# A change to a kernel

A Trainium2 kernel in raw Bass. Each change is traced through the code before it is run; then its result is given, and at the end why.

## The inputs

From the reference program:

~~~python
kernel_name = 'mk_flamingo_gated_d1_seqx_r2_8a8de3'
~~~

The reference program's inputs, by name, type and shape:

~~~text
x: float32 [8, 224, 2048]
ctx_1024: float32 [8, 750, 512]
mask_SxS2_ff0: float32 [224, 750]
g_xattn: float32 [1]
g_ffn: float32 [1]
L0_ffn_Wq: float32 [64, 2048]
L0_ffn_Wr: float32 [48, 64]
L0_ffn_aux_keys: float32 [512, 64]
L0_ffn_aux_values: float32 [512, 2048]
L0_ffn_Wvd: float32 [128, 2048]
L0_ffn_Wvu: float32 [2048, 128]
L0_ffn_Wu1: float32 [512, 2048]
L0_ffn_bu1: float32 [512]
L0_ffn_Wu2: float32 [1, 512]
L0_ffn_bu2: float32 [1]
L0_ffn_gate_w1: float32 []
L0_ffn_gate_bias: float32 []
L0_ffn_log_rel: float32 [512]
~~~

## The kernel

This version passes the check below. Parts that the changes do not touch are left out, as marked.

~~~python
from contextlib import ExitStack
import concourse.bass as bass
from concourse import mybir
ALU = mybir.AluOpType
ACT = mybir.ActivationFunctionType
AX = mybir.AxisListType
F32 = mybir.dt.float32
BF16 = mybir.dt.bfloat16
BATCH, SEQ, HID = 8, 224, 2048
CTX, CDIM = 750, 512
HEADS, KV = 32, 8
REP = HEADS // KV
D = HID // HEADS
GW = REP * D
TOP = 128
REST = SEQ - TOP
QUAD = TOP // REP
NB = REST // QUAD
NCH = 6
CW = 768
LAST = CTX - 5 * 128
MAIN = 512
MID = CTX - MAIN
GROUPS = BATCH * KV
PAIRS = GROUPS // 2
UNITS = REP + NB
NU = GROUPS * UNITS
EPS = 1e-5
BOT, RDIM, NSLOT, TOPK, VB, F1 = 64, 48, 512, 8, 128, HID // 4
KC = HID // 128
ROWS = BATCH * SEQ
TILES = ROWS // 128
B_TILES = TILES - BATCH
TAU_LOW, TAU_HIGH, EARLY_EXIT = 0.5, 2.0, 0.05
STAGE_SLOTS = 3
LATE_STATS = {1: (4, 5), 2: (6, 7), 3: (8, 9), 4: (10, 11), 5: (12, 13)}
EARLY = 3
EARLY_AT = GROUPS - 1 - 4 * EARLY
LOG_STEP = 6
Z_HALVED = 5
WVU_PIECES = range(4, 8)
FINISH = {8: (0, 1), 9: (2, 3), 10: (4, 5), 11: (6, 7), 12: (8, 9), 13: (10,), 14: (11, 12, 13)}
GATES = (range(0, 7), range(7, 9), range(9, 10), range(10, 11), range(11, 12), range(12, 13))
ONE_EXP_CAP = 80.0
EULER = 2.718281828459045
RING = 3
QUARTERED = 4
def high(ap):
    return ap.bitcast(BF16)[..., 1::2]
def chunk_rows(c):
    return LAST if c == NCH - 1 else 128
def evac_on_dve(n):
    return False
def evacs_before(n, on_dve):
    whole, part = divmod(n, UNITS)
    return sum(whole + (1 if m < part else 0) for m in range(UNITS) if evac_on_dve(m) == on_dve)
def flamingo_block(nc, x_top, x_rest, k_t, v_rows, mask, g_x, av_t, wvd_t, w1_t, wq_t, wr, wr_rows_in, keys_t, log_rel, rel, b1, w2, wvu_t,
                   scalars, spill, out):
    with ExitStack() as ctx:
        def sb(name, shape, dt=F32):
            return ctx.enter_context(nc.sbuf_tensor(name, shape, dt))
        def pb(name, shape):
            return ctx.enter_context(nc.psum_tensor(name, shape, F32))
        def sem(name):
            return ctx.enter_context(nc.semaphore(name))
        ident = sb("ident", [128, 128])
        ones = sb("ones", [128, 128])
        tanh_gx = sb("tanh_gx", [128, 1])
# ... lines 69 to 71 left out
        mv_rest = sb("mv_rest", [QUAD, NB, 2])
        quad = sb("quad", [128, 128])
        own_mv = sb("own_mv", [128, NB, 2])
        own_dev = sb("own_dev", [128, NB])
        own_sq = sb("own_sq", [128, NB])
        own_sum = sb("own_sum", [128, NB])
        ln_mv = sb("ln_mv", [128, 1 + NB, 2])
        ln_ve = sb("ln_ve", [128, 1 + NB])
        ln_half = sb("ln_half", [128, 1 + NB])
# ... lines 81 to 113 left out
        KEEP = BATCH * HID + KC * F1 + KC * F1 // 2 + 2 * KC * BOT + 2 * NSLOT
        SHARED = 23368
        arena = sb("arena", [128, KEEP + SHARED])
        used = {"keep": 0, "attention": KEEP, "ffn": KEEP}
        def carve(phase, shape, dt=F32):
# ... lines 119 to 131 left out
            elif len(shape) == 5:
                ap = ap.rearrange("p (a b c d) -> p a b c d", a=shape[1], b=shape[2], c=shape[3])
            return ap
        xa = carve("keep", [128, BATCH, HID])
        w1_raw = carve("keep", [128, KC, F1])
# ... lines 137 to 144 left out
        wvu_lo = arena[:, wq_at:wq_at + HID // 2].bitcast(BF16)
        mask_sb = carve("attention", [128, 1 + NB, CTX])
        s_sb = carve("attention", [128, RING, CW])
        p_sb = carve("attention", [128, RING, CW])
        p_lo = carve("attention", [128, RING, CW], BF16)
        xn_top = carve("attention", [128, 2, 2 * GW])
        xn_rest = carve("attention", [128, NB, KV * D])
        k_raw = carve("attention", [128, 2, CTX])
        k_lo = carve("attention", [128, 2, CTX], BF16)
        v_raw = carve("attention", [128, 2, NCH, D])
        v_hi = carve("attention", [128, 2, NCH, D + 1], BF16)
        v_lo = carve("attention", [128, 2, NCH, D], BF16)
        q_t = carve("attention", [128, 2, 2, UNITS, 128], BF16)
        xb = carve("attention", [128, 3, NB, KV * D])
# ... lines 159 to 165 left out
        wvd_stage = slots[:, :, 2 * NSLOT:2 * NSLOT + 2 * VB].rearrange("p s (k n) -> p s k n", k=2)
        v2_lo = keys_raw[:, 0:2 * VB].bitcast(BF16).rearrange("p (m n) -> p m n", m=4)
        w_lo = keys_raw[:, 2 * VB:4 * VB].bitcast(BF16).rearrange("p (m n) -> p m n", m=4)
        v2 = carve("ffn", [128, 4, VB])
        b1_rows = carve("ffn", [128, F1])
        w2_rows = carve("ffn", [128, F1])
        w_rows = carve("ffn", [128, NSLOT])
        w_t = carve("ffn", [128, 4, 128])
        z_cat = carve("ffn", [128, TILES, 2, 128], BF16)
        v2_hi = carve("ffn", [128, 4, VB], BF16)
        carve("ffn", [128, 8])
        q_aug = carve("ffn", [128, 128])
        q_cat = carve("ffn", [128, 128], BF16)
        rel_rows = carve("ffn", [128, NSLOT])
        q_tmp = carve("ffn", [128, BOT])
        q_rows = carve("ffn", [128, BOT])
        g_rows = carve("ffn", [128, F1])
        wvu = carve("ffn", [128, HID])
        psum = pb("psum", [128, 8, 512])
        flat_ps = psum[:, :, :].rearrange("p b n -> p (b n)")
        mix_ps = psum[:, 6:8, :]
        def score_at(n):
            return 0 if n % 2 == 0 else 2 * 512 - MID
        def score_cols(n, main):
            if n % 2 == 0:
                return slice(0, MAIN) if main else slice(MAIN, CTX)
            return slice(MID, CTX) if main else slice(0, MID)
        def turned_at(n):
            return 3 * 512 + n % 2 * CW
        def main_chunks(n):
            return range(0, 4) if n % 2 == 0 else range(2, NCH)
        def mid_chunks(n):
            return range(4, NCH) if n % 2 == 0 else range(0, 2)
        consts_set = sem("consts_set")
        ident_ready = sem("ident_ready")
        pads_zero = sem("pads_zero")
        v_ones_set = sem("v_ones_set")
        gx_loaded = sem("gx_loaded")
        gx_tanh = sem("gx_tanh")
        mask_loaded = sem("mask_loaded")
        mask_rest_loaded = sem("mask_rest_loaded")
        quad_set = sem("quad_set")
        own_merged = sem("own_merged")
        own_averaged = sem("own_averaged")
        own_step = sem("own_step")
        own_spread = sem("own_spread")
        rest_joined = sem("rest_joined")
        rest_widened = sem("rest_widened")
        top_loaded = [sem(f"top_loaded{b}") for b in range(BATCH)]
        rest_loaded = [sem(f"rest_loaded{i}") for i in range(3)]
        top_summed = sem("top_summed")
        rest_summed = sem("rest_summed")
        rest_gathered = sem("rest_gathered")
        rest_merged = sem("rest_merged")
# ... lines 220 to 238 left out
        scored = sem("scored")
        maxed = sem("maxed")
        exped = sem("exped")
        turned = sem("turned")
        evac_a = sem("evac_a")
        evac_v = sem("evac_v")
        p_split = sem("p_split")
        valued = sem("valued")
# ... lines 247 to 319 left out
        def place(k):
            window, m = divmod(k, UNITS)
            return window, m
        def turned_slot(n):
            u, m = n // UNITS % 2, n % UNITS
            if m < REP:
                return m % 2, (0 if u == 0 else 5) + m // 2
            return u, 2 + (m - REP)
        def turn_range(window):
            return range(0, 4) if window % 2 == 0 else range(4, 7)
        FIRST_TURNS = (range(0, 2), range(2, 5), range(5, 7))
        FIRST_BANK = (1, 0, 1)
        def queries_before(pair):
            return 4 * pair + 2 if pair else 0
        def evac_wait(eng, n):
            if evac_on_dve(n):
                eng.wait_ge(evac_v, evacs_before(n + 1, True))
            else:
                eng.wait_ge(evac_a, evacs_before(n + 1, False))
        def rows_of(t):
            return xa[:, t, :] if t < BATCH else x2b[:, t - BATCH, :]
        def finish_part(t, i):
            tiles = FINISH.get(t, ())
            if len(tiles) == 1:
                return (tiles[0], i // 2) if i % 2 == 0 else None
            return (tiles[i // 4], i % 4) if tiles else None
        ORDER = [u for t in sorted(FINISH) for u in FINISH[t]]
        def parts_before(u, n):
            return 4 * ORDER.index(u) + n
        TAIL = FINISH[TILES]
        TAIL_SEQ = (7, 0, 1, 3, 4, 5, 2, 7, 0, 1, 3, 4)
        TAIL_BANKS = {(u, n): TAIL_SEQ[4 * i + n] for i, u in enumerate(TAIL) for n in range(4)}
        def tail_user(u, n):
            at = 4 * TAIL.index(u) + n
            users = [k for k in range(at) if TAIL_SEQ[k] == TAIL_SEQ[at]]
            return users[-1] if users else None
        def aux_ps(u, n):
            return psum[:, TAIL_BANKS.get((u, n), 7), :]
        FIRST = -2 * UNITS
        TO_CLOSE = 2
        @block.sync
        def _(sp):
            def load_rest(b):
                sp.dma_start(xb[:, b % 3], x_rest[b]).then_inc(rest_loaded[b % 3], 16)
            def load_top(b):
                sp.dma_start(xa[:, b, :], x_top[b]).then_inc(top_loaded[b], 16)
            def load_k(g):
                for part in range(2):
                    sp.dma_start(k_raw[D * part:D * part + D, g % 2, :], k_t[g]).then_inc(k_loaded[g % 2], 16)
            def load_v(g):
                sp.dma_start(v_raw[:, g % 2], v_rows[g].rearrange("p (c d) -> p c d", c=NCH)).then_inc(v_loaded[g % 2], 16)
            def gather_rest(b):
                sp.wait_ge(rest_summed, b + 1)
                for r in range(REP):
                    sp.dma_start(gathered[:, :, r, :], stats_rest[QUAD * r:QUAD * r + QUAD]).then_inc(rest_gathered, 16)
            def spread_rest(b):
                sp.wait_ge(rest_merged, b)
                for r in range(REP):
                    sp.dma_start(ln_mv[QUAD * r:QUAD * r + QUAD, 1:1 + NB, :], mv_rest[:]).then_inc(rest_spread, 16)
            def spill_rest(b):
                sp.wait_ge(x_added, KV * (b + 1))
                for r in range(REP):
                    for j in range(NB):
                        at = b * REST + j * QUAD
                        sp.dma_start(spill[at:at + QUAD].rearrange("i (g r d) -> i g r d", g=KV, r=REP)[:, :, r, :],
                                     xb[QUAD * r:QUAD * r + QUAD, b % 3, j].rearrange("i (g d) -> i g d", g=KV)).then_inc(spilled[b % 3], 16)
# ... lines 386 to 421 left out
            def load_piece(i):
                slot = i % STAGE_SLOTS
                sp.dma_start(av_stage[:, slot], av_t[i]).then_inc(v2_loaded[slot], 16)
                sp.dma_start(wvd_stage[:, slot], wvd_t[i]).then_inc(v2_loaded[slot], 16)
# ... lines 426 to 452 left out
        def _(pool):
            pool.memset(ident[:, :], 0.0).then_inc(consts_set, 1)
            pool.wait_ge(consts_set, 1)
            pool.affine_select(out=ident[:, :], in_=ident[:, :], compare_op=ALU.not_equal, fill=1.0,
# ... lines 457 to 464 left out
            pool.wait_ge(consts_set, 2)
            pool.memset(quad[:, :], 0.0).then_inc(quad_set, 1)
            for q in range(REP):
                pool.wait_ge(quad_set, q + 1)
# ... lines 469 to 471 left out
            def root(i, cols):
                if i == 0:
                    pool.wait_ge(top_merged, 1)
                elif i == 1:
                    pool.wait_ge(rest_joined, 1)
                else:
                    pool.wait_ge(rest_spread, 16 * REP * (i - 1))
                    pool.wait_ge(top_merged, i)
                pool.tensor_scalar(ln_ve[:, cols], ln_mv[:, cols, 1], EPS, float(D), ALU.add, ALU.mult).then_inc(ln_ve_done, 1)
            def factors(i, cols):
                pool.wait_ge(ln_ve_done, i + 1)
# ... lines 483 to 490 left out
                pool.wait_ge(ln_scale_done, 2 * i + 1)
                pool.tensor_tensor(ln_neg[:, cols], ln_mv[:, cols, 0], ln_scale[:, cols], ALU.mult).then_inc(ln_scale_done, 1)
                pool.wait_ge(ln_scale_done, 2 * i + 2)
                pool.tensor_tensor(ln_bias[:, cols], ln_neg[:, cols], ln_minus[:, cols], ALU.mult).then_inc(ln_done, 1)
            def split_k(g):
                pool.wait_ge(k_loaded[g % 2], 32 * (g // 2 + 1))
                if g >= 2:
                    pool.wait_ge(scored, UNITS * (g - 1))
                pool.tensor_tensor(k_lo[:, g % 2, :], k_raw[:, g % 2, :], high(k_raw[:, g % 2, :]),
                                   ALU.subtract).then_inc(k_split, 1)
            steps = [0]
            def small(ins):
                steps[0] += 1
                ins.then_inc(small_step, 1)
                pool.wait_ge(small_step, steps[0])
            def root2(first, last):
                cols = slice(first, last)
                pool.wait_ge(mv2_done, last)
                small(pool.tensor_tensor(ga[:, cols], mv_all[:, cols, 1], eps_col[:, cols], ALU.add))
                pool.tensor_tensor(rstd_all[:, cols], ga[:, cols], half_col[:, cols], ALU.pow).then_inc(rstd2_done, last - first)
            whole = slice(0, 1 + NB)
            top_col, rest_cols = slice(0, 1), slice(1, 1 + NB)
# ... lines 513 to 522 left out
            for k in range(FIRST, NU):
                window, m = place(k)
                n = k + 2
                if 0 <= n < NU:
                    evac_wait(pool, n)
                    pool.tensor_tensor(p_lo[:, n % RING, :], p_sb[:, n % RING, :], high(p_sb[:, n % RING, :]),
                                       ALU.subtract).then_inc(p_split, 1)
# ... lines 530 to 560 left out
            def split_w(t):
                pool.wait_ge(w_t_ready, t + 1)
                if t > Z_HALVED:
                    pool.wait_ge(z_summed, t)
                pool.tensor_tensor(w_lo, w_t, high(w_t), ALU.subtract).then_inc(w_split, 1)
# ... lines 566 to 594 left out
            def sigmoid(cols):
                small(pool.tensor_scalar(gb[:, cols], ga[:, cols], ONE_EXP_CAP, None, ALU.min))
                small(pool.tensor_tensor(ga[:, cols], euler[:, cols], gb[:, cols], ALU.pow))
                small(pool.tensor_scalar(gb[:, cols], ga[:, cols], 1.0, None, ALU.add))
                small(pool.tensor_tensor(ga[:, cols], gb[:, cols], minus_one[:, cols], ALU.pow))
# ... lines 600 to 621 left out
            def column(i):
                return last_col[:, i:i + 1]
            pool.wait_ge(weighed, TILES)
            small(pool.tensor_tensor(ga[:, u:u + 1], wsum_all[:, u:u + 1], one, ALU.pow))
# ... lines 626 to 639 left out
        def _(act):
# ... lines 641 to 643 left out
            def norm_top(pair):
                b, at = pair // 4, pair % 4 * 2 * GW
                act.wait_ge(ln_done, b + 2 if b else 1)
                act.activation(xn_top[:, pair % 2, :], xa[:, b, at:at + 2 * GW], ACT.Identity, bias=ln_bias[:, 0:1],
                               scale=ln_scale[:, 0:1]).then_inc(top_normed, 1)
            def norm_rest(b, j):
                act.wait_ge(ln_done, b + 2)
                act.activation(xn_rest[:, j, :], xb[:, b % 3, j, :], ACT.Identity, bias=ln_bias[:, 1 + j:2 + j],
                               scale=ln_scale[:, 1 + j:2 + j]).then_inc(rest_normed, 1)
            def round_h(t, j):
                act.wait_ge(h_turned, 4 * t + j + 1)
                if t >= 1:
                    act.wait_ge(w1_quarter, 4 * (t - 1) + j + 1)
                act.activation(h_hi[:, j], psum[:, j % 2, :].rearrange("p (k n) -> p k n", k=4), ACT.Copy).then_inc(h_hi_done, 1)
            def round_q(bank, pair, half, turns, count):
                act.wait_ge(q_turned, count)
                act.activation(q_t[D * half:D * half + D, pair % 2, half, turns[0]:turns[-1] + 1, :],
                               mix_ps[D * half:D * half + D, bank, 0:128 * len(turns)].rearrange("p (t n) -> p t n", n=128),
                               ACT.Copy).then_inc(q_hi_done, 1)
            def round_first(i):
                for half in range(2):
                    round_q(FIRST_BANK[i], 0, half, FIRST_TURNS[i], i + 1)
            norm_top(0)
            round_first(0)
            for k in range(FIRST, NU):
                window, m = place(k)
                n = k + 2
                if 0 <= n < NU and not evac_on_dve(n):
                    act.wait_ge(turned, n + 1)
                    act.activation(p_sb[:, n % RING, :], flat_ps[:, turned_at(n):turned_at(n) + CW], ACT.Copy).then_inc(evac_a, 1)
                n = k + 4
                if 0 <= n < NU:
                    act.wait_ge(maxed, n + 1)
                    act.activation(s_sb[:, n % RING, 0:CTX], s_sb[:, n % RING, 0:CTX], ACT.Exp, bias=neg_max[:, n % 4, :],
                                   scale=-1.0).then_inc(exped, 1)
                g = window + 1
                if m == 0 and 0 <= g < GROUPS:
                    act.wait_ge(v_loaded[g % 2], 16 * (g // 2 + 1))
                    if g >= 2:
                        act.wait_ge(valued, UNITS * (g - 1))
                    else:
                        act.wait_ge(v_ones_set, 1)
                    act.activation(v_hi[:, g % 2, :, 0:D], v_raw[:, g % 2], ACT.Copy).then_inc(v_hi_done, 1)
                pair = window // 2 + 1
                if m == 4 and 1 <= pair < PAIRS:
                    act.wait_ge(q_turned, window + 4)
                if k in (-3, -2):
                    round_first(k + 4)
                later = (window - 3) // KV + 1
                if m == 6 and window >= 1:
                    if window % KV in (1, 2):
# ... lines 695 to 701 left out
                if window == 2 and m == 2:
                    act.wait_ge(small_loaded, 80)
                    act.activation(tanh_gf[:, :], scal[:, 0:1], ACT.Tanh).then_inc(gf_tanh, 1)
                    act.activation(keys_hi[:, :], keys_raw, ACT.Copy, scale=float(BOT) ** -0.5).then_inc(keys_hi_done, 1)
                if window == 3 and m == 2:
                    act.wait_ge(weights_loaded, 16)
                    act.activation(wq_cat[:, :, 0:BOT], wq_raw, ACT.Copy).then_inc(wq_hi_done, 1)
                if k in (NU - 4, NU - 3):
                    round_h(0, k - (NU - 4))
            def base(u):
                act.wait_ge(base_ready, 1)
                act.activation(rows_of(u), rows_of(u), ACT.Identity, bias=base_bias[:, u:u + 1],
                               scale=base_scale[:, u:u + 1]).then_inc(base_done, 1)
            def query_lo(t):
                act.wait_ge(query_quarter, 4 * t + 4)
                if t >= 1:
                    act.wait_ge(q_joined, t)
                act.activation(q_tmp, psum[:, 3, BOT:2 * BOT], ACT.Copy).then_inc(q_half, 1)
            def store_quarter(u, n):
                act.wait_ge(y_added, parts_before(u, n + 1))
                act.dma_start(out[u, :, 512 * n:512 * n + 512], rows_of(u)[:, 512 * n:512 * n + 512]).then_inc(out_stored, 16)
            def query_hi(t):
                act.wait_ge(q_ready, t + 1)
                if t >= 1:
                    act.wait_ge(routed, t)
                act.activation(q_cat[0:BOT, :], q_aug[0:BOT, :], ACT.Copy).then_inc(q_cat_hi, 1)
            def gelu(t):
                act.wait_ge(preact_done, t + 1)
                act.activation(g_rows, g_rows, ACT.Gelu_apprx_tanh).then_inc(gelu_done, 1)
            def weigh(t):
                act.wait_ge(selected, t + 1)
                act.activation(w_rows, w_rows, ACT.Exp, bias=neg_top[:, :], scale=-1.0, accum_out=wsum_all[:, t:t + 1]).then_inc(weighed, 1)
            def copy_w(t):
                act.wait_ge(w_turned, t + 1)
                act.activation(w_t, psum[:, 6, :].rearrange("p (m n) -> p m n", m=4), ACT.Copy).then_inc(w_t_ready, 1)
            def round_z(t):
                act.wait_ge(z_summed, t + 1)
                act.activation(z_cat[:, t, 0, :], psum[:, 6, 0:128], ACT.Copy).then_inc(z_ready, 1)
            round_h(0, 2)
            round_h(0, 3)
            act.wait_ge(rk_summed, 1)
            act.wait_ge(spilled[(BATCH - 3) % 3], 16 * REP * NB * ((BATCH - 3) // 3 + 1))
            act.activation(g_rows[0:RDIM, :], psum[0:RDIM, 5, :], ACT.Copy, scale=float(RDIM) ** -0.5).then_inc(rk_ready, 1)
            round_h(1, 0)
            act.wait_ge(route_summed, 1)
            act.activation(rk_aug[0:BOT, :], psum[0:BOT, 4, :], ACT.Copy).then_inc(tables_ready, 1)
            round_h(1, 1)
            round_h(1, 2)
            query_lo(0)
            query_hi(0)
            for t in range(1, TILES):
                if t + 1 <= TILES:
                    round_h(t, 3)
                if t == 1:
                    act.wait_ge(v2_piece, KC // 2)
                    act.activation(v2, psum[:, 6, :].rearrange("p (m n) -> p m n", m=4), ACT.Copy).then_inc(v2_ready, 1)
                if t == 1:
                    weigh(0)
# ... lines 760 to 793 left out
        def _(pe):
            pe.wait_ge(ident_ready, 1)
            def turn_first(i):
                pe.wait_ge(top_normed, 1)
                if i == 1:
                    pe.wait_ge(rest_first, NB)
                if i == 2:
                    pe.wait_ge(q_split, 2)
                turn_rows(0, FIRST_TURNS[i], FIRST_BANK[i])
            def turn_q(window):
                pair = window // 2 + 1
                if pair == 1:
                    pe.wait_ge(top_second, 1)
                else:
                    pe.wait_ge(top_normed, pair)
                if pair >= 4:
                    pe.wait_ge(rest_normed, NB * (pair // 4 - 1) + (2 if pair % 4 == 0 and window % 2 == 0 else NB))
                if window == 0:
                    pe.wait_ge(rest_widened, NB)
                    pe.wait_ge(q_split, 6)
                if window >= 1:
                    pe.wait_ge(x_added, window)
                turn_rows(pair, turn_range(window), (window + 1) % 2)
            def turn_rows(pair, turns, bank):
                at = pair % 4 * 2 * D
                for i, turn in enumerate(turns):
                    if turn < 2:
                        src = xn_top[:, pair % 2, turn * 128:turn * 128 + 128]
                    elif turn < 2 + NB:
                        src = xn_rest[:, turn - 2, at:at + 2 * D]
                    else:
                        src = xn_top[:, pair % 2, GW + (turn - 5) * 128:GW + (turn - 5) * 128 + 128]
                    mm = pe.transpose(mix_ps[:, bank, i * 128:(i + 1) * 128], src, ident[:, :])
                mm.then_inc(q_turned, 1)
            def score_main(n):
                g, m = n // UNITS, n % UNITS
                pair = g // 2
                half, turn = turned_slot(n)
                if m == 0:
                    pe.wait_ge(k_split, g + 1)
                if g % 2 == 0 and m in (0, 1):
                    pe.wait_ge(q_split, queries_before(pair) + m + 1)
                if pair == 0 and (g, m) == (0, REP):
                    pe.wait_ge(q_split, 3)
                if pair == 0 and g == 1 and m in (0, 1):
                    pe.wait_ge(q_split, 5 + m)
                if pair > 0 and (g % 2, m) in ((0, UNITS - 1), (1, 1)):
                    pe.wait_ge(q_split, queries_before(pair) + 3 + half)
                if n >= 2:
                    pe.wait_ge(maxed, n - 1)
                for i in range(2):
                    cols = score_cols(n, True)
                    kk = high(k_raw[:, g % 2, cols]) if i == 0 else k_lo[:, g % 2, cols]
                    pe.matmul(flat_ps[:, score_at(n) + cols.start:score_at(n) + cols.stop], q_t[:, pair % 2, half, turn, :], kk,
                              start=(i == 0), stop=(i == 1))
            def score_mid(n):
                g = n // UNITS
                half, turn = turned_slot(n)
                if n >= 1:
                    pe.wait_ge(maxed, n)
                for i in range(2):
                    cols = score_cols(n, False)
                    kk = high(k_raw[:, g % 2, cols]) if i == 0 else k_lo[:, g % 2, cols]
                    mm = pe.matmul(flat_ps[:, score_at(n) + cols.start:score_at(n) + cols.stop], q_t[:, g // 2 % 2, half, turn, :], kk,
                                   start=(i == 0), stop=(i == 1))
                mm.then_inc(scored, 1)
            def turn_main(n):
                pe.wait_ge(exped, n + 1)
                if n == 0:
                    pe.wait_ge(pads_zero, 1)
                if n >= 2:
                    evac_wait(pe, n - 2)
                for c in main_chunks(n):
                    at = turned_at(n) + c * 128
                    pe.transpose(flat_ps[:, at:at + 128], s_sb[:, n % RING, c * 128:(c + 1) * 128], ident[:, :])
            def turn_mid(n):
                if n >= 1:
                    evac_wait(pe, n - 1)
                for c in mid_chunks(n):
                    at = turned_at(n) + c * 128
                    mm = pe.transpose(flat_ps[:, at:at + 128], s_sb[:, n % RING, c * 128:(c + 1) * 128], ident[:, :])
                mm.then_inc(turned, 1)
            def value(n):
                g, m = n // UNITS, n % UNITS
                u = g % 2
                if m == 0:
                    pe.wait_ge(v_split, g + 1)
                    if g >= 2:
                        pe.wait_ge(x_added, g - 1)
                    pe.wait_ge(q_split, min(2 * g + 6, 4 * PAIRS + 2) if g else 4)
                evac_wait(pe, n)
                at = m * (D + 1)
                o = mix_ps[:, g % 2, at:at + D + 1]
                for c in range(NCH):
                    rows = chunk_rows(c)
                    hi = high(p_sb[0:rows, n % RING, c * 128:(c + 1) * 128])
                    pe.matmul(o, hi, v_hi[0:rows, u, c, :], start=(c == 0), stop=False, skip_group_check=True)
                    pe.matmul(o[:, 0:D], hi, v_lo[0:rows, u, c, :], start=False, stop=False, skip_group_check=True)
                pe.wait_ge(p_split, n + 1)
                for c in range(NCH):
                    rows = chunk_rows(c)
                    lo = p_lo[0:rows, n % RING, c * 128:(c + 1) * 128]
                    mm = pe.matmul(o, lo, v_hi[0:rows, u, c, :], start=False, stop=(c == NCH - 1), skip_group_check=True)
                mm.then_inc(valued, 1)
            def turn_h(t, j):
                pe.wait_ge(h_staged, 4 * t + j + 1)
                if t == 0 and j == 0:
                    pe.wait_ge(maxed, NU)
                if t >= 1 or j >= 2:
                    pe.wait_ge(h_split, 4 * t + j - 1)
                for k in range(4):
                    mm = pe.transpose(psum[:, j % 2, k * 128:(k + 1) * 128], h_rows[:, j % 2, k * 128:(k + 1) * 128], ident[:, :])
                mm.then_inc(h_turned, 1)
            def sum_wide(t, j, halves=range(2)):
                if 0 in halves:
# ... lines 909 to 913 left out
                for kk in range(2 * halves[0], 2 * halves[-1] + 2):
                    k = 4 * j + kk
                    for n, (h, w) in enumerate(((h_hi, high(w1_raw[:, k, :])), (h_hi, w1_lo[:, k, :]), (h_lo, high(w1_raw[:, k, :])))):
                        mm = pe.matmul(psum[:, 2, :], h[:, j, kk, :], w, start=(k == 0 and n == 0), stop=(k == KC - 1 and n == 2))
                if 1 in halves:
                    mm.then_inc(w1_quarter, 1)
            def sum_query(t, j):
                pe.wait_ge(h_split, 4 * t + j + 1)
                if t == 0 and j == 0:
                    pe.wait_ge(wq_split, 2)
                    pe.wait_ge(evac_a, evacs_before(NU, False))
                if j == 0 and t >= 1:
                    pe.wait_ge(q_ready, t)
                for kk in range(4):
                    k = 4 * j + kk
                    pe.matmul(psum[:, 3, 0:2 * BOT], h_hi[:, j, kk, :], wq_cat[:, k, :], start=(k == 0), stop=False, skip_group_check=True)
                    mm = pe.matmul(psum[:, 3, 0:BOT], h_lo[:, j, kk, :], wq_cat[:, k, 0:BOT], start=False, stop=(k == KC - 1),
                                   skip_group_check=True)
                mm.then_inc(query_quarter, 1)
            turn_first(0)
            pe.wait_ge(quad_set, 1 + REP)
            pe.wait_ge(own_merged, 1)
            pe.matmul(psum[:, 5, 0:NB], quad[:, :], own_mv[:, :, 0], start=True, stop=True).then_inc(own_averaged, 1)
            for k in range(FIRST, NU):
                window, m = place(k)
                if 0 <= k + 2 < NU:
                    turn_main(k + 2)
                    turn_mid(k + 2)
                if 0 <= k + 5 < NU:
                    score_main(k + 5)
                if k >= 0:
                    value(k)
                if k in (NU - 4, NU - 3):
                    turn_h(0, k - (NU - 4))
                if k == NU - 2:
                    sum_wide(0, 0)
                if 0 <= k + 5 < NU:
                    score_mid(k + 5)
                if k + 5 == 0:
                    pe.wait_ge(own_step, 3)
                    pe.matmul(psum[:, 3, 0:NB], quad[:, :], own_sum[:, :], start=True, stop=True).then_inc(own_spread, 1)
                if m == 2 and 1 <= window // 2 + 1 < PAIRS:
                    turn_q(window)
                if k in (-3, -2):
                    turn_first(k + 4)
            def sum_v2(pieces):
                for i in pieces:
                    pe.wait_ge(v2_loaded[i % STAGE_SLOTS], 32 * (1 + i // STAGE_SLOTS))
                    for kk in range(2):
                        for m in range(4):
                            mm = pe.matmul(psum[:, 6, m * 128:(m + 1) * 128], av_stage[:, i % STAGE_SLOTS, kk, m * 128:(m + 1) * 128],
                                           wvd_stage[:, i % STAGE_SLOTS, kk, :], start=(i == 0 and kk == 0 and m == 0),
                                           stop=(i == KC // 2 - 1 and kk == 1), skip_group_check=True)
                    mm.then_inc(v2_piece, 1)
            def aux_part(t, i):
                part = finish_part(t, i)
                if part is None:
                    return
                u, n = part
                if ORDER.index(u) == 0 and n == 0:
                    pe.wait_ge(wvu_split, len(WVU_PIECES))
                    pe.wait_ge(mean_scaled, 1)
# ... lines 976 to 989 left out
                elif bank == 2:
                    pe.wait_ge(preact_done, TILES)
                cols = slice(512 * n, 512 * n + 512)
                for first, (z, w) in enumerate(((0, high(wvu[:, cols])), (0, wvu_lo[:, cols]), (1, high(wvu[:, cols])))):
                    mm = pe.matmul(aux_ps(u, n), z_cat[:, u, z, :], w, start=(first == 0), stop=(first == 2))
                mm.then_inc(aux_summed, 1)
            def turn_w(t):
                pe.wait_ge(weighed, t + 1)
                if t == 0:
                    pe.wait_ge(v2_ready, 1)
                if t >= 1:
                    pe.wait_ge(z_split, t)
                for m in range(4):
                    mm = pe.transpose(psum[:, 6, m * 128:(m + 1) * 128], w_rows[:, m * 128:(m + 1) * 128], ident[:, :])
                mm.then_inc(w_turned, 1)
            def sum_z(t):
                if t < Z_HALVED:
# ... lines 1007 to 1009 left out
                else:
# ... lines 1011 to 1013 left out
                    for m in range(4):
                        for n, (v, w) in enumerate(((v2_hi[:, m, :], high(w_t[:, m, :])), (v2_hi[:, m, :], w_lo[:, m, :]),
                                                    (v2_lo[:, m, :], high(w_t[:, m, :])))):
                            mm = pe.matmul(psum[:, 6, 0:128], v, w, start=(m == 0 and n == 0), stop=(m == 3 and n == 2))
                mm.then_inc(z_summed, 1)
            def turn_query(t):
                pe.wait_ge(q_joined, t + 1)
                pe.transpose(psum[0:BOT, 3, 128:256], q_rows, ident[:, :]).then_inc(query_turned, 1)
            def route(t):
                pe.wait_ge(q_ready, t + 1)
# ... lines 1024 to 1032 left out
                pe.matmul(psum[:, 5, :], q_cat, keys_hi[:, :], start=True, stop=False)
                pe.matmul(psum[:, 5, :], q_cat, keys_lo[:, :], start=False, stop=True).then_inc(routed, 1)
            turn_h(0, 2)
            turn_h(0, 3)
            sum_query(0, 0)
            pe.wait_ge(small_loaded, 80)
            pe.matmul(psum[0:RDIM, 5, :], wr_t[:, :], keys_raw[0:BOT, :], start=True, stop=True).then_inc(rk_summed, 1)
            sum_wide(0, 1)
            sum_query(0, 1)
            turn_h(1, 0)
            pe.wait_ge(rk_ready, 1)
            pe.matmul(psum[0:BOT, 4, :], wr_rows[:, :], g_rows[0:RDIM, :], start=True, stop=True).then_inc(route_summed, 1)
            pe.wait_ge(x_added, GROUPS)
            sum_v2(range(0, 2))
# ... lines 1047 to 1058 left out
            for t in range(1, TILES):
# ... lines 1060 to 1085 left out
                if t == LOG_STEP:
                    pe.wait_ge(log_summed, 1)
                    pe.matmul(psum[:, 7, 0:1], ones[:, :], log_sum[:, 0:1], start=True, stop=True).then_inc(mean_summed, 1)
                sum_wide(t, 3, range(0, 1))
                aux_part(t, 6)
# ... lines 1091 to 1101 left out
        def _(dve):
            dve.memset(s_sb[:, :, CTX:CW], 0.0).then_inc(pads_zero, 1)
            dve.memset(v_hi[:, :, :, :], 1.0).then_inc(v_ones_set, 1)
            dve.memset(rk_aug[:, :], 0.0).then_inc(pads_set, 1)
            def top_stats(b, c):
                if c == 0:
                    dve.wait_ge(top_loaded[b], 16)
                ins = dve.bn_stats(stats_top[:, c, :], xa[:, b, 512 * c:512 * c + 512])
                if c == 3:
                    ins.then_inc(top_summed, 1)
            def rest_stats(b, j):
                if j == 0:
                    dve.wait_ge(rest_loaded[b % 3], 16 * (b // 3 + 1))
                ins = dve.bn_stats(stats_rest[:, j, :], xb[:, b % 3, j, :])
                if j == NB - 1:
                    ins.then_inc(rest_summed, 1)
            def merge_top(b):
                dve.wait_ge(top_summed, b + 1)
                dve.bn_aggr(ln_mv[:, 0, :], stats_top[:, :, :]).then_inc(top_merged, 1)
            def merge_rest(b):
                dve.wait_ge(rest_gathered, 16 * REP * b)
                for j in range(NB):
                    ins = dve.bn_aggr(mv_rest[:, j, :], gathered[:, j, :, :])
                ins.then_inc(rest_merged, 1)
            def split_q(bank, pair, half, turns, count):
                if pair == 0:
                    dve.wait_ge(q_hi_done, count)
                else:
                    dve.wait_ge(q_hi_own, count - 6)
                dve.tensor_tensor(q_t[D - D * half:2 * D - D * half, pair % 2, half, turns[0]:turns[-1] + 1, :],
                                  mix_ps[D * half:D * half + D, bank, 0:128 * len(turns)].rearrange("p (t n) -> p t n", n=128),
                                  q_t[D * half:D * half + D, pair % 2, half, turns[0]:turns[-1] + 1, :],
                                  ALU.subtract).then_inc(q_split, 1)
            def split_first(i):
                for half in range(2):
                    split_q(FIRST_BANK[i], 0, half, FIRST_TURNS[i], 2 * i + half + 1)
            for c in range(4):
                top_stats(0, c)
            merge_top(0)
            for j in range(NB):
                rest_stats(0, j)
            dve.wait_ge(rest_summed, 1)
            for j in range(NB):
                ins = dve.bn_aggr(own_mv[:, j, :], stats_rest[:, j, :])
            ins.then_inc(own_merged, 1)
            split_first(0)
            dve.wait_ge(own_averaged, 1)
            dve.tensor_tensor(own_dev[:, :], own_mv[:, :, 0], psum[:, 5, 0:NB], ALU.subtract).then_inc(own_step, 1)
            dve.wait_ge(own_step, 1)
            dve.tensor_tensor(own_sq[:, :], own_dev[:, :], own_dev[:, :], ALU.mult).then_inc(own_step, 1)
            dve.wait_ge(own_step, 2)
            dve.tensor_tensor(own_sum[:, :], own_sq[:, :], own_mv[:, :, 1], ALU.add).then_inc(own_step, 1)
            dve.tensor_copy(ln_mv[:, 1:1 + NB, 0], psum[:, 5, 0:NB])
            dve.wait_ge(own_spread, 1)
            dve.tensor_copy(ln_mv[:, 1:1 + NB, 1], psum[:, 3, 0:NB]).then_inc(rest_joined, 1)
            dve.wait_ge(mask_loaded, 16)
            dve.wait_ge(gx_tanh, 1)
            def add_part(g, units):
                b, slot = g // KV, g % KV
                o = mix_ps[:, g % 2, 0:UNITS * (D + 1)].rearrange("p (m e) -> p m e", m=UNITS)
                if units[0] == 0:
                    dve.wait_ge(valued, UNITS * (g + 1))
                    inverse = mix_ps[:, g % 2, 512 - UNITS:512]
                    dve.reciprocal(inverse, o[:, :, D]).then_inc(den_done, 1)
                    dve.wait_ge(den_done, 2 * g + 1)
                    dve.tensor_scalar(r_den[:, :], inverse, tanh_gx[:, 0:1], None, ALU.mult).then_inc(den_done, 1)
                    dve.wait_ge(den_done, 2 * g + 2)
                for m in units:
                    if m < REP:
                        xs = xa[:, b, slot * GW + m * D:slot * GW + m * D + D]
                    else:
                        xs = xb[:, b % 3, m - REP, slot * D:slot * D + D]
                    ins = dve.scalar_tensor_tensor(xs, o[:, m, 0:D], r_den[:, m:m + 1], xs, ALU.mult, ALU.add)
                if units[-1] == UNITS - 1:
                    ins.then_inc(x_added, 1)
            def stats_of(t):
                if t >= BATCH:
                    dve.wait_ge(x2_loaded[t - BATCH], 16)
                if t >= 1:
                    dve.wait_ge(mv2_done, t)
                for c in range(4):
                    bank_stats(t, c)
                merge2(t)
            def bank_stats(t, c):
                ins = dve.bn_stats(bn2[:, c, :], rows_of(t)[:, 512 * c:512 * c + 512])
                if c == 3:
                    ins.then_inc(bn2_done, 1)
            def merge2(t):
                dve.wait_ge(bn2_done, t + 1)
                dve.bn_aggr(mv_all[:, t, :], bn2[:, :, :]).then_inc(mv2_done, 1)
            def stage_h(t, j):
                rows = rows_of(t)
                if j == 0:
                    dve.wait_ge(rstd2_done, t + 1)
                if t >= 1 or j >= 2:
                    dve.wait_ge(h_turned, 4 * t + j - 1)
                dve.tensor_scalar(h_rows[:, j % 2, :], rows[:, 512 * j:512 * j + 512], mv_all[:, t, 0:1], rstd_all[:, t:t + 1],
                                  ALU.subtract, ALU.mult).then_inc(h_staged, 1)
            def next_stats(window, m):
                if (window, m) in ((0, 2), (0, 5), (1, 2), (1, 5)):
                    for j in {(0, 2): (0, 1), (0, 5): (2,)}.get((window, m), ()):
                        rest_stats(1, j)
                    for c in {(1, 2): (0, 1), (1, 5): (2, 3)}.get((window, m), ()):
                        top_stats(1, c)
                b, at = divmod(window + 5, KV)
                b += 1
                if m == 2 and window >= 3 and b < BATCH and at < NB:
                    rest_stats(b, at)
                elif m == 2 and window >= 3 and b < BATCH and at < NB + 4:
                    top_stats(b, at - NB)
            def split_h(t, j):
                dve.wait_ge(h_hi_done, 4 * t + j + 1)
                dve.tensor_tensor(h_lo[:, j], psum[:, j % 2, :].rearrange("p (k n) -> p k n", k=4), h_hi[:, j],
                                  ALU.subtract).then_inc(h_split, 1)
            for k in range(FIRST, NU + TO_CLOSE):
                window, m = place(k)
                n = k + 4
                if n == REP:
                    dve.wait_ge(mask_rest_loaded, 16)
                if 0 <= n < NU:
                    dve.wait_ge(scored, n + 1)
                    dve.tensor_tensor_reduce(s_sb[:, n % RING, 0:CTX], flat_ps[:, score_at(n):score_at(n) + CTX],
                                             mask_sb[:, max(n % UNITS - REP + 1, 0), :],
                                             -1.0, 3.4e38, ALU.add, ALU.min, neg_max[:, n % 4, :]).then_inc(maxed, 1)
                n = k + 2
                if 0 <= n < NU and evac_on_dve(n):
                    dve.wait_ge(turned, n + 1)
                    dve.tensor_copy(p_sb[:, n % RING, :], flat_ps[:, turned_at(n):turned_at(n) + CW]).then_inc(evac_v, 1)
                if m == 0 and window >= 1:
                    add_part(window - 1, range(0, 3))
                if m == 1 and window >= 1:
                    add_part(window - 1, range(3, UNITS))
                pair = window // 2 + 1
                if m == 3 and 1 <= pair < PAIRS:
                    turns = turn_range(window)
                    dve.wait_ge(q_turned, window + 4)
                    for half in range(2):
                        dve.tensor_copy(q_t[D * half:D * half + D, pair % 2, half, turns[0]:turns[-1] + 1, :],
                                        mix_ps[D * half:D * half + D, (window + 1) % 2, 0:128 * len(turns)].rearrange("p (t n) -> p t n", n=128)
                                        ).then_inc(q_hi_own, 1)
                if m in (4, 5) and 1 <= pair < PAIRS:
                    split_q((window + 1) % 2, pair, m - 4, turn_range(window), 2 * (window + 3) + m - 4 + 1)
                if k in (-2, -1):
                    split_first(k + 3)
                next_stats(window, m)
                b = window // KV + 1
                if 0 <= window < GROUPS and b < BATCH:
                    if window % KV == 2 and m == 2:
                        merge_top(b)
# ... lines 1251 to 1272 left out
            def dot(t):
                dve.wait_ge(gelu_done, t + 1)
                dve.tensor_tensor_reduce(g_rows, g_rows, w2_rows, 1.0, 0.0, ALU.mult, ALU.add, learned[:, t:t + 1]).then_inc(dotted, 1)
# ... lines 1276 to 1293 left out
            def preact(t):
                if t == 0:
                    dve.wait_ge(rows_loaded, 32)
                dve.wait_ge(w1_quarter, 4 * t + 4)
                if t >= 1:
                    dve.wait_ge(dotted, t)
                dve.tensor_tensor(g_rows, psum[:, 2, :], b1_rows, ALU.add).then_inc(preact_done, 1)
            def join_query(t):
                dve.wait_ge(q_half, t + 1)
                if t >= 1:
                    dve.wait_ge(query_turned, t)
                dve.tensor_tensor(q_rows, psum[:, 3, 0:BOT], q_tmp, ALU.add).then_inc(q_joined, 1)
            def place_query(t):
                dve.wait_ge(query_turned, t + 1)
                if t >= 1:
                    dve.wait_ge(routed, t)
                dve.tensor_copy(q_aug[0:BOT, :], psum[0:BOT, 3, 128:256]).then_inc(q_ready, 1)
            def split_query(t):
                dve.wait_ge(q_cat_hi, t + 1)
                dve.tensor_tensor(q_cat[BOT:128, :], q_aug[0:BOT, :], q_cat[0:BOT, :], ALU.subtract).then_inc(q_cat_done, 1)
            def finish(t, i):
                part = finish_part(t, i)
                if part is None:
                    return
                u, n = part
                if n == 0:
                    dve.wait_ge(base_done, ORDER.index(u) + 1)
                    if u < TILES - 1:
                        dve.wait_ge(gate_ready, u + 1)
                dve.wait_ge(aux_summed, parts_before(u, n) + 1)
                rows = rows_of(u)[:, 512 * n:512 * n + 512]
                dve.scalar_tensor_tensor(rows, aux_ps(u, n), aux_scale[:, u:u + 1], rows, ALU.mult, ALU.add).then_inc(y_added, 1)
            def split_z(t):
                dve.wait_ge(z_ready, t + 1)
                dve.tensor_tensor(z_cat[:, t, 1, :], psum[:, 6, 0:128], z_cat[:, t, 0, :], ALU.subtract).then_inc(z_split, 1)
            def late_stats(t, i):
                if t not in LATE_STATS:
                    return
                u, c = LATE_STATS[t][i // 4], i % 4
                if c == 0:
                    if u >= BATCH:
                        dve.wait_ge(x2_loaded[u - BATCH], 16)
                    dve.wait_ge(mv2_done, u)
                bank_stats(u, c)
                if c == 3:
                    merge2(u)
# ... lines 1340 to 1411 left out
_OUT = (BATCH, SEQ, HID)
def kernel(**inputs):
# ... lines 1414 to 1447 left out
    for name, v in laid.items():
        v = _np.ascontiguousarray(v)
        arrays[f"in_{name}"] = v
        args.append(nc.dram_tensor(f"in_{name}", v.shape, _mybir.dt.from_np(v.dtype), kind="ExternalInput").ap())
    spill = nc.dram_tensor("spill", (BATCH * REST, HID), F32, kind="Internal").ap()
    o = nc.dram_tensor("out_0", (TILES, 128, HID), F32, kind="ExternalOutput").ap()
# ... lines 1454 to 1460 left out
~~~

## The check

Each version is built for the chip and then run in the instruction-level simulator with its race detector on. The run must end, and the outputs must be finite and agree with the reference within bounds. A version can fail by a data race, a semaphore race, a deadlock, NaN or inf, wrong values, a read of memory that it has not written, or a refusal by the build. The simulator fills memory that was never written with NaN and refuses most reads of bytes that still belong to an earlier tile.

## Change 1, to the kernel above

~~~diff
--- before.py
+++ after.py
@@ -20,7 +20,7 @@
 CW = 768
 LAST = CTX - 5 * 128
 MAIN = 512
-MID = CTX - MAIN
+HALF = 64
 GROUPS = BATCH * KV
 PAIRS = GROUPS // 2
 UNITS = REP + NB
@@ -184,18 +184,11 @@
         psum = pb("psum", [128, 8, 512])
         flat_ps = psum[:, :, :].rearrange("p b n -> p (b n)")
         mix_ps = psum[:, 6:8, :]
+        turned_ps = psum[:, 4:6, 0:CW // 2].rearrange("p h (c q) -> p h c q", q=HALF)
         def score_at(n):
-            return 0 if n % 2 == 0 else 2 * 512 - MID
-        def score_cols(n, main):
-            if n % 2 == 0:
-                return slice(0, MAIN) if main else slice(MAIN, CTX)
-            return slice(MID, CTX) if main else slice(0, MID)
-        def turned_at(n):
-            return 3 * 512 + n % 2 * CW
-        def main_chunks(n):
-            return range(0, 4) if n % 2 == 0 else range(2, NCH)
-        def mid_chunks(n):
-            return range(4, NCH) if n % 2 == 0 else range(0, 2)
+            return n % 2 * 2 * 512
+        def score_cols(main):
+            return slice(0, MAIN) if main else slice(MAIN, CTX)
         consts_set = sem("consts_set")
         ident_ready = sem("ident_ready")
         pads_zero = sem("pads_zero")
@@ -670,7 +663,7 @@
                 n = k + 2
                 if 0 <= n < NU and not evac_on_dve(n):
                     act.wait_ge(turned, n + 1)
-                    act.activation(p_sb[:, n % RING, :], flat_ps[:, turned_at(n):turned_at(n) + CW], ACT.Copy).then_inc(evac_a, 1)
+                    act.activation(p_sb[:, n % RING, :].rearrange("p (c h q) -> p h c q", h=2, q=HALF), turned_ps, ACT.Copy).then_inc(evac_a, 1)
                 n = k + 4
                 if 0 <= n < NU:
                     act.wait_ge(maxed, n + 1)
@@ -842,36 +835,29 @@
                 if n >= 2:
                     pe.wait_ge(maxed, n - 1)
                 for i in range(2):
-                    cols = score_cols(n, True)
+                    cols = score_cols(True)
                     kk = high(k_raw[:, g % 2, cols]) if i == 0 else k_lo[:, g % 2, cols]
                     pe.matmul(flat_ps[:, score_at(n) + cols.start:score_at(n) + cols.stop], q_t[:, pair % 2, half, turn, :], kk,
                               start=(i == 0), stop=(i == 1))
             def score_mid(n):
                 g = n // UNITS
                 half, turn = turned_slot(n)
-                if n >= 1:
-                    pe.wait_ge(maxed, n)
                 for i in range(2):
-                    cols = score_cols(n, False)
+                    cols = score_cols(False)
                     kk = high(k_raw[:, g % 2, cols]) if i == 0 else k_lo[:, g % 2, cols]
                     mm = pe.matmul(flat_ps[:, score_at(n) + cols.start:score_at(n) + cols.stop], q_t[:, g // 2 % 2, half, turn, :], kk,
                                    start=(i == 0), stop=(i == 1))
                 mm.then_inc(scored, 1)
-            def turn_main(n):
+            def turn_unit(n):
                 pe.wait_ge(exped, n + 1)
                 if n == 0:
                     pe.wait_ge(pads_zero, 1)
-                if n >= 2:
-                    evac_wait(pe, n - 2)
-                for c in main_chunks(n):
-                    at = turned_at(n) + c * 128
-                    pe.transpose(flat_ps[:, at:at + 128], s_sb[:, n % RING, c * 128:(c + 1) * 128], ident[:, :])
-            def turn_mid(n):
                 if n >= 1:
                     evac_wait(pe, n - 1)
-                for c in mid_chunks(n):
-                    at = turned_at(n) + c * 128
-                    mm = pe.transpose(flat_ps[:, at:at + 128], s_sb[:, n % RING, c * 128:(c + 1) * 128], ident[:, :])
+                for c in range(NCH):
+                    for h in range(2):
+                        rows = slice(HALF * h, HALF * h + HALF)
+                        mm = pe.transpose(psum[:, 4 + h, c * HALF:(c + 1) * HALF], s_sb[rows, n % RING, c * 128:(c + 1) * 128], ident[rows, rows])
                 mm.then_inc(turned, 1)
             def value(n):
                 g, m = n // UNITS, n % UNITS
@@ -937,8 +923,7 @@
             for k in range(FIRST, NU):
                 window, m = place(k)
                 if 0 <= k + 2 < NU:
-                    turn_main(k + 2)
-                    turn_mid(k + 2)
+                    turn_unit(k + 2)
                 if 0 <= k + 5 < NU:
                     score_main(k + 5)
                 if k >= 0:
@@ -951,7 +936,7 @@
                     score_mid(k + 5)
                 if k + 5 == 0:
                     pe.wait_ge(own_step, 3)
-                    pe.matmul(psum[:, 3, 0:NB], quad[:, :], own_sum[:, :], start=True, stop=True).then_inc(own_spread, 1)
+                    pe.matmul(psum[:, 4, 0:NB], quad[:, :], own_sum[:, :], start=True, stop=True).then_inc(own_spread, 1)
                 if m == 2 and 1 <= window // 2 + 1 < PAIRS:
                     turn_q(window)
                 if k in (-3, -2):
@@ -1153,7 +1138,7 @@
             dve.tensor_tensor(own_sum[:, :], own_sq[:, :], own_mv[:, :, 1], ALU.add).then_inc(own_step, 1)
             dve.tensor_copy(ln_mv[:, 1:1 + NB, 0], psum[:, 5, 0:NB])
             dve.wait_ge(own_spread, 1)
-            dve.tensor_copy(ln_mv[:, 1:1 + NB, 1], psum[:, 3, 0:NB]).then_inc(rest_joined, 1)
+            dve.tensor_copy(ln_mv[:, 1:1 + NB, 1], psum[:, 4, 0:NB]).then_inc(rest_joined, 1)
             dve.wait_ge(mask_loaded, 16)
             dve.wait_ge(gx_tanh, 1)
             def add_part(g, units):
@@ -1226,7 +1211,7 @@
                 n = k + 2
                 if 0 <= n < NU and evac_on_dve(n):
                     dve.wait_ge(turned, n + 1)
-                    dve.tensor_copy(p_sb[:, n % RING, :], flat_ps[:, turned_at(n):turned_at(n) + CW]).then_inc(evac_v, 1)
+                    dve.tensor_copy(p_sb[:, n % RING, :].rearrange("p (c h q) -> p h c q", h=2, q=HALF), turned_ps).then_inc(evac_v, 1)
                 if m == 0 and window >= 1:
                     add_part(window - 1, range(0, 3))
                 if m == 1 and window >= 1:
~~~

### Trace

1. Hunks in order.
- `MID` removed, `HALF = 64` added.
- `turned_ps = psum[:, 4:6, 0:384]` as [128, h=2, c=6, q=64]. `score_at(n)` becomes 0 or 1024. `score_cols` loses `n`. `turned_at`, `main_chunks`, `mid_chunks` removed.
- ScalarE evacuation reads `turned_ps` and writes `p_sb` as "p h c q"; `turned`, `evac_a`.
- `score_main` uses columns 0:512, `score_mid` uses 512:750 and loses `wait_ge(maxed, n)`.
- `turn_main` and `turn_mid` become `turn_unit`: 12 transposes of 64 rows into banks 4 and 5; the wait on evac n-2 goes, n-1 stays.
- The loop calls `turn_unit(k + 2)`.
- The `own_spread` matmul and its VectorE copy move from bank 3 to bank 4.
- The VectorE evacuation is changed alike; `evac_on_dve` returns False, so it is never emitted.

2. Constants. REP = 4, D = 64, QUAD = 32, NB = 3, UNITS = 7, NU = 448, FIRST = -14. `MID` appeared in the printed code only in the removed helpers. Left-out ranges (among them aux_part, sum_wide, sum_z, route) cannot be checked for it or for bank use.

3. Score banks. Even n: main at flat 0:512 (bank 0), mid at 512:750 (bank 1). Odd n: 1024:1536 (bank 2), 1536:1774 (bank 3). Each matmul stays inside one bank, with 512 or 238 columns. Each pair has `start=(i == 0)`, and each bank holds one group at a time. The reader takes `score_at(n):score_at(n) + CTX`, exactly the written columns.

4. Did the removed `wait_ge(maxed, n)` guard something still shared? Before, bank 1 held the mid part of both parities. Now unit n shares banks only with n-2. `score_main(n)` waits `maxed >= n - 1`, which is the reduce of unit n-2 finished: n = 2 waits 1, n = 200 waits 199, n = 447 waits 446. `score_mid(n)` follows on the same queue in the same trip k = n-5, so that wait covers it. `scored` rides on the last mid matmul; the Trainium skill, "PSUM — Partial Sum Buffer", states that matmuls start and complete in program order, so the main part is complete too. Closed.

5. Transpose shapes and layout. Input `s_sb[rows, ., 128c:128c+128]` is [64, 128], identity block `ident[rows, rows]` is [64, 64] with ones on its diagonal, output [128, 64] fp32 at partition 0. Both operands start at partition 0 (h = 0) or 64 (h = 1), a legal tile row. The output holds context position 128c+p, query 64h+q at bank 4+h, column 64c+q; the largest column is 383. The copy writes it to `p_sb` column 128c + 64h + q: 6·2·64 = 768 = CW, the layout `value` reads as `c * 128:(c + 1) * 128`. Both access patterns have three free dims, with the partition in dim 0 only. All 384 columns of both banks are written before `turned`. `s_sb` columns 750:768 are covered by `pads_zero`.

6. Row tiles. Do two row tiles write one bank? The same skill page warns that different row tiles must not write one bank at once. h = 0 goes only to bank 4 and h = 1 only to bank 5. Neighbours on TensorE: `score_main` writes bank 0 or 2, `score_mid` bank 1 or 3, `turn_q`, `turn_first` and `value` banks 6 and 7, and `turn_h(0, 0)` bank 0. No neighbour shares a bank. `turned` rides on the last transpose (c = 5, h = 1); the Trainium skill, "TensorE: Matmul & The Clock Gate", states that a single increment on the last tile's matmul is sound, as they end in program order.

7. Single turned buffer. `turn_unit(n)` waits `evac_a >= evacs_before(n, False)` = n, the copy of unit n-1 finished: n = 1 waits 1, n = 7 waits 7, n = 447 waits 447. That implies the dropped n-2 wait. The copy of n waits `turned >= n + 1`, and the next writer waits for it, so ScalarE and TensorE never meet in banks 4 and 5. Overwriting `p_sb` slot n % 3: `value(n - 3)` is issued in trip n-3, before `turn_unit(n)` in trip n-2, and its low matmuls waited `p_split`; `turned` therefore follows both readers. Cycle? ScalarE in trip k runs evac(k+2), then exp(k+4). `turn_unit(n)` needs evac(n-1), from trip n-3, and exp(n), from trip n-4; both need only earlier TensorE work, and `turn_mid` held these waits already. No deadlock.

8. `s_sb` slot reuse. The reduce of unit n writes slot n % 3 after `scored >= n + 1`. `turn_unit(n - 3)` is issued at the top of trip n-5, before `score_mid(n)` in that trip, so `scored` follows the last read.

9. Bank 4 at the start. The `own_spread` matmul sits at k = -5, after `own_step >= 3`; `own_sum` is written by then. VectorE reads bank 4 after `own_spread >= 1`. The next writer is `turn_unit(0)` at k = -2, which waits `exped >= 1`, behind `maxed >= 1`, raised by the reduce of unit 0, which VectorE runs after both copies in its FIFO queue. The bank-4 copy also raises `rest_joined`, which GpSimd `root(1)` awaits; `turn_first(1)` at k = -3 waits `rest_first >= NB`, whose producer is left out and not relied on. The bank-5 copy `ln_mv[:, 1:1 + NB, 0]` has no increment of its own. It precedes the reduce on the same engine, and its successor raises `rest_joined`. Bank 5 is first overwritten at unit 0 now instead of unit 1; the ordering edge is the same chain, `maxed` to `exped`. While the bank-4 matmul runs, VectorE may read bank 5, a different bank. Bank 3 now first gets `score_mid(1)` at k = -4, and with the move nothing reads it earlier.

10. The tail. `turn_h(0, 0)` at k = 444 waits `maxed >= NU`, so banks 0 to 3 are free of score reads before `turn_h`, `sum_wide` (bank 2) and `sum_query` (bank 3). `sum_query(0, 0)` waits `evac_a >= 448`, and the later matmuls into bank 5 (`rk_summed`) and bank 4 (`route_summed`) follow it on TensorE, so the last evacuation is finished. Those start with `start=True`. SBUF and PSUM sizes are unchanged.

11. Weighing. No race, cycle or unwritten read follows from the printed lines, and the data reaching `value` is the same as before. The riskiest new access is `turn_unit(n)` overwriting the single buffer in banks 4 and 5, closed by `evac_wait(pe, n - 1)`; next is unit 0 over the statistics in those banks, closed by `pe.wait_ge(exped, n + 1)`. The remaining exposure is how the builder treats a 64-row transpose from partition 64, which the tiling rules allow. The forecast is a pass.

Verdict before the run: it passes the check (chance of passing: 80 in 100).

### Result

The version passed the check. It also gave the right result on a Trainium2 chip.

## Why change 1 passed

A near version failed with a data race:

~~~text
PsumBankConflict: PSUM bank conflict (core 0): PE WRITE(psum) and the earlier PE WRITE(psum) both use PSUM bank 3, partitions 0-31, and nothing orders them: the earlier instruction is PE instruction #20 and engine PE is only synchronized with PE instructions through #12. PSUM collision: two Tensor Engine matmuls from different row tiles (stationary operands at SBUF partitions 0 and 64, tiling mode 64x128) write the same PSUM bank quadrant (partitions 0-127 and 0-127) without ordering. The PE array runs different row tiles of one tiling mode concurrently; on trn2 this is NRT error 1004 (PSUM_COLLISION) at 4 or more fp32 columns per matmul and silently wrong sums at 1-2 columns.
[cut]
~~~

From that version to this one (the hunks that bear on the fault; 6 others are left out):

~~~diff
--- before.py
+++ after.py
@@ -185,16 +185,9 @@
         flat_ps = psum[:, :, :].rearrange("p b n -> p (b n)")
         mix_ps = psum[:, 6:8, :]
+        turned_ps = psum[:, 4:6, 0:CW // 2].rearrange("p h (c q) -> p h c q", q=HALF)
         def score_at(n):
-            return 0 if n % 2 == 0 else 2 * 512 - MID
-        def score_cols(n, main):
-            if n % 2 == 0:
-                return slice(0, MAIN) if main else slice(MAIN, CTX)
-            return slice(MID, CTX) if main else slice(0, MID)
-        def turned_at(n):
-            return 3 * 512 + n % 2 * CW
-        def main_chunks(n):
-            return range(0, 4) if n % 2 == 0 else range(2, NCH)
-        def mid_chunks(n):
-            return range(4, NCH) if n % 2 == 0 else range(0, 2)
+            return n % 2 * 2 * 512
+        def score_cols(main):
+            return slice(0, MAIN) if main else slice(MAIN, CTX)
         consts_set = sem("consts_set")
         ident_ready = sem("ident_ready")
@@ -671,5 +664,5 @@
                 if 0 <= n < NU and not evac_on_dve(n):
                     act.wait_ge(turned, n + 1)
-                    act.activation(p_sb[:, n % RING, :], flat_ps[:, turned_at(n):turned_at(n) + CW], ACT.Copy).then_inc(evac_a, 1)
+                    act.activation(p_sb[:, n % RING, :].rearrange("p (c h q) -> p h c q", h=2, q=HALF), turned_ps, ACT.Copy).then_inc(evac_a, 1)
                 n = k + 4
                 if 0 <= n < NU:
@@ -850,35 +843,20 @@
                 g = n // UNITS
                 half, turn = turned_slot(n)
-                if n >= 1:
-                    pe.wait_ge(maxed, n)
                 for i in range(2):
-                    cols = score_cols(n, False)
+                    cols = score_cols(False)
                     kk = high(k_raw[:, g % 2, cols]) if i == 0 else k_lo[:, g % 2, cols]
                     mm = pe.matmul(flat_ps[:, score_at(n) + cols.start:score_at(n) + cols.stop], q_t[:, g // 2 % 2, half, turn, :], kk,
                                    start=(i == 0), stop=(i == 1))
                 mm.then_inc(scored, 1)
-            def turn_half(n, c, half):
-                rows = slice(64 * half, 64 * half + 64)
-                at = turned_at(n) + c * 128 + 64 * half
-                return pe.transpose(flat_ps[:, at:at + 64], s_sb[rows, n % RING, c * 128:(c + 1) * 128], ident[rows, rows])
-            def main_halves(n):
-                return [(c, half) for c in tuple(main_chunks(n))[2:] for half in range(2)]
-            def mixed_halves(n):
-                own, shared = tuple(main_chunks(n))[:2], tuple(mid_chunks(n))
-                first = [pair for i in range(2) for pair in ((own[i], 0), (shared[i], 1))]
-                return first + [pair for i in range(2) for pair in ((shared[i], 0), (own[i], 1))]
-            def turn_main(n):
+            def turn_unit(n):
                 pe.wait_ge(exped, n + 1)
                 if n == 0:
                     pe.wait_ge(pads_zero, 1)
-                if n >= 2:
-                    evac_wait(pe, n - 2)
-                for c, half in main_halves(n):
-                    turn_half(n, c, half)
-            def turn_mid(n):
                 if n >= 1:
                     evac_wait(pe, n - 1)
-                for c, half in mixed_halves(n):
-                    mm = turn_half(n, c, half)
+                for c in range(NCH):
+                    for h in range(2):
+                        rows = slice(HALF * h, HALF * h + HALF)
+                        mm = pe.transpose(psum[:, 4 + h, c * HALF:(c + 1) * HALF], s_sb[rows, n % RING, c * 128:(c + 1) * 128], ident[rows, rows])
                 mm.then_inc(turned, 1)
             def value(n):
~~~

The riskiest place is `turn_unit`. It issues 64-row transposes from SBUF partitions 0 and 64 back to back, with no wait between them. The Trainium skill, "PSUM — Partial Sum Buffer", states that different row tiles must not write one bank at the same time, and the message agrees. `psum[:, 4 + h, c * HALF:(c + 1) * HALF]` satisfies this: h = 0 writes only bank 4, and h = 1 only bank 5. The copy through `turned_ps` restores column 128c + 64h + q. `evac_wait(pe, n - 1)` keeps the next unit out until that copy ends.

The near version placed both halves side by side: `at = turned_at(n) + c * 128 + 64 * half`. For n = 0, `turned_at` is 1536, and `main_halves` begins with (2, 0), (2, 1). These start at flat columns 1792 and 1856, both in bank 3 (1536 to 2047). That is likely the pair in the message, which names bank 3 and partitions 0 and 64.

The original kernel also packed chunks into one bank, but its transposes took all 128 rows, so no second row tile existed. This version also ran correctly on the chip; no chip run of the near version is shown.

The trace in hindsight. The forecast was right. Step 6 decided it, by checking that each row tile has its own bank.

Two phrases are false, and neither affects the outcome. Step 2 says `MID` appeared "only in the removed helpers"; it stood in `score_at` and `score_cols`, which were rewritten, while the three removed helpers never used it. Step 7 says "`turn_mid` held these waits already"; it held only `evac_wait(pe, n - 1)`, and the `exped` wait was in `turn_main`.

Steps 2 and 10 left the omitted ranges unchecked. The pass shows no leftover `MID` and no detected bank clash there. It also settles step 11's doubt: the 64-row transpose from partition 64 builds and gave the right result on the chip.

To carry over. When a full-height matmul or transpose is split into row tiles at different start partitions, compute the PSUM bank of each tile's output. Different row tiles of one tiling mode must not write the same PSUM bank quadrant without ordering: give them different banks, or put a wait or an explicit drain between them, because disjoint columns of one bank do not suffice.
